# A change to a kernel

A Trainium2 kernel in raw Bass. Each change is traced through the code before it is run; then its result is given, and at the end why.

## The inputs

From the reference program:

~~~python
kernel_name = 'mk_gnn_preln_d4_gnn_r8_c6f7a5'
~~~

The reference program's inputs, by name, type and shape:

~~~text
x: float32 [6250, 96]
src: int32 [200000]
dst: int32 [200000]
edge_attr_32: float32 [200000, 32]
L0_gnn_W_in: float32 [96, 96]
L0_gnn_b_in: float32 [96]
L0_gnn_gcn_W: float32 [3, 96, 96]
L0_gnn_gcn_b: float32 [3, 96]
L0_gnn_W_out: float32 [96, 96]
L0_gnn_b_out: float32 [96]
L1_gnn_W1: float32 [96, 96]
L1_gnn_b1: float32 [96]
L1_gnn_a1: float32 [1]
L1_gnn_W2: float32 [96, 96]
L1_gnn_b2: float32 [96]
L2_gnn_mW1: float32 [128, 96]
L2_gnn_mb1: float32 [96]
L2_gnn_mW2: float32 [96, 96]
L2_gnn_mb2: float32 [96]
L2_gnn_gW1: float32 [128, 96]
L2_gnn_gb1: float32 [96]
L2_gnn_gW2: float32 [96, 1]
L2_gnn_gb2: float32 [1]
L2_gnn_uW1: float32 [192, 96]
L2_gnn_ub1: float32 [96]
L2_gnn_uW2: float32 [96, 96]
L2_gnn_ub2: float32 [96]
L2_gnn_ln_g: float32 [96]
L2_gnn_ln_b: float32 [96]
L3_gnn_qW: float32 [96, 96]
L3_gnn_kW: float32 [96, 96]
L3_gnn_vW: float32 [96, 96]
~~~

## The kernel

This version passes the check below. Parts that the changes do not touch are left out, as marked.

~~~python
from contextlib import ExitStack
import numpy as np
import concourse.bass as bass
from concourse import mybir
F32 = mybir.dt.float32
BF16 = mybir.dt.bfloat16
I32 = mybir.dt.int32
ALU = mybir.AluOpType
ACT = mybir.ActivationFunctionType
AX_X = mybir.AxisListType.X
N = 6250
E = 200000
D = 96
# ... lines 14 to 16 left out
P = 128
TILES = -(-N // P)
# ... lines 19 to 23 left out
CH = 125
STEPS = E // CH
U = 16
# ... lines 27 to 32 stand in the diff
TRASH = P
AROWS = 50 * P
assert AROWS >= N + TRASH
# ... lines 36 to 39 left out
PARTS = 3
HALF = (TILES + 1) // 2
GW = 3 * D
# ... lines 43 to 46 left out
C_ID, C_TRI, C_IOTA = 0, P, 2 * P
C_BEFORE = C_IOTA + GRP * P
C_TRASH = C_BEFORE + P
C_GRP = C_TRASH + 1
# ... lines 51 to 58 stand in the diff
    c[:, C_TRI:C_TRI + P] = np.triu(np.ones((P, P)))
    c[:, C_IOTA:C_IOTA + GRP * P] = np.arange(GRP * P)
    c[:, C_BEFORE:C_BEFORE + P] = np.tril(np.ones((P, P)), -1)
# ... lines 62 to 64 left out
def build(nc, x, src, dst, src_rows, dst_rows, edge_t, consts, weights, bias, gcn_b, scalars, gate_w, mg_edge, out):
    def dram(name, shape, dt=F32):
        return nc.dram_tensor(name, shape, dt, kind="Internal").ap()
    table = dram("table", (NPAD, D))
    table_mg = dram("table_mg", (NPAD, 2 * D))
# ... lines 70 to 77 stand in the diff
    def by_chunk(ap):
        return ap.rearrange("(p s) f -> p s f", p=CH)
    def by_tile(ap):
        return ap.rearrange("(t p) f -> p t f", p=P)
    with ExitStack() as ctx:
        def sb(name, shape, dt=F32):
            return ctx.enter_context(nc.sbuf_tensor(name, shape, dt))
        def ps(name, shape, dt=F32):
            return ctx.enter_context(nc.psum_tensor(name, shape, dt))
        def sem(name):
            return ctx.enter_context(nc.semaphore(name))
# ... lines 89 to 91 left out
        V = sb("V", [P, TILES, D])
        AGG = sb("AGG", [P, TILES, AW])
        G = sb("G", [P, 2, U, GW])
        A = sb("A", [P, 2, U, 2 * D])
        R = sb("R", [CH, 2, U, AW])
        M = sb("M", [CH, U, AW])
        EA = sb("EA", [P, 2, EG, CH])
        keep = sb("keep", [CH, STEPS])
        kp = sb("kp", [CH, 2, U])
        si = [sb(f"si{h}", [CH, U], I32) for h in (0, 1)]
        di = [sb(f"di{h}", [CH, U], I32) for h in (0, 1)]
        ai = [sb(f"ai{h}", [CH, U], I32) for h in (0, 1)]
        vi = [sb(f"vi{h}", [CH, U], BF16) for h in (0, 1)]
        cont = sb("cont", [CH, 1])
# ... lines 106 to 112 stand in the diff
        B = sb("B", [P, len(BIASES) + 3, D])
        gw2 = sb("gw2", [P, D])
        sc = sb("sc", [P, 2])
        BD = sb("BD", [P, EG, 2, D])
        hT = sb("hT", [D, 2, GRP * P])
        deg = sb("deg", [P, TILES])
# ... lines 119 to 125 stand in the diff
        scratch = AGG[:, :, :].rearrange("p t f -> p (t f)")
        dst_i = scratch[0:CH, 0:STEPS].bitcast(I32)
        dst_hi = scratch[0:CH, STEPS:2 * STEPS]
        dst_lo = scratch[0:CH, 2 * STEPS:3 * STEPS]
        OH = M[:, :, :].rearrange("p u f -> p (u f)")[:, 0:2 * GRP * P].rearrange("p (k n) -> p k n", k=2)
        g_flat = G[:, :, :, :].rearrange("p h u f -> p (h u f)")
        a_flat = A[:, :, :, :].rearrange("p h u f -> p (h u f)")
# ... lines 133 to 148 left out
        zeros_bf = a_flat[:, 0:TILES * P // 2].bitcast(BF16)
# ... lines 150 to 152 left out
        krow = V[:, :, :].rearrange("p t f -> p (t f)")[0:CH, 0:2 * U * CH].bitcast(I32).rearrange(
# ... lines 154 to 156 left out
        fill_zeros = g_flat[0:CH, 2304:2304 + FILL_W]
        gmg = [G[0:CH, h, :, 0:2 * D] for h in (0, 1)]
        p_tr = [ps(f"p_tr{k}", [P, 512]) for k in (0, 1)]
# ... lines 160 to 165 stand in the diff
        flags_ready = sem("flags_ready")
        flags_summed = sem("flags_summed")
        flag_ready = sem("flag_ready")
        cleared = sem("cleared")
        adj_cleared = sem("adj_cleared")
        fill_cleared = sem("fill_cleared")
# ... lines 172 to 189 left out
        hT_ready = sem("hT_ready")
        product = sem("product")
        product_used = sem("product_used")
        table_ready = sem("table_ready")
# ... lines 194 to 200 stand in the diff
        open_ready = sem("open_ready")
        edge_landed = [sem(f"edge_landed{h}") for h in (0, 1)]
        edge_product = sem("edge_product")
        edge_added = sem("edge_added")
        gelu_done = sem("gelu_done")
# ... lines 206 to 213 left out
        fill_landed = [sem(f"fill_landed{h}") for h in (0, 1)]
        heads_landed = sem("heads_landed")
        nodes_spread = sem("nodes_spread")
# ... lines 217 to 222 left out
        scattered = [[sem(f"scattered{n}_{a}") for a in range(ACCS)] for n in range(ATTEND + 1)]
# ... lines 224 to 227 left out
        sp_passed = sem("sp_passed")
        block = ctx.enter_context(nc.Block())
        def wait(eng, s, v):
            if not isinstance(v, int) or v > 0:
                eng.wait_ge(s, v)
        def first(i):
            return isinstance(i, int) and i == 0
# ... lines 235 to 246 left out
        def passed(eng, s):
            eng.sem_inc(s, 1)
# ... lines 249 to 255 left out
        def acc_steps(a):
            return len(range(a, U, ACCS))
# ... lines 258 to 261 left out
        def wait_scattered(eng, n, i, h):
            if not first(i):
                for a in range(ACCS):
                    eng.wait_ge(scattered[n][a], i * (32 * acc_steps(a)) + 16 * acc_steps(a) * (h - 1))
        at_batch = lambda i, h: bass.ds(i * (2 * U) + U * h, U)
# ... lines 267 to 269 left out
        def _(sp):
            def load(to, of, slow=False):
                sp.dma_start(to, of, allow_slow_non_contiguous=slow).then_inc(inputs_landed, 16)
            sp.wait_ge(keys_cleared, 4)
            for rows, to in ((src_c, key_s), (dst_c, key_d)):
                sp.dma_start(to[:, LAGS:LAGS + STEPS], rows).then_inc(keys_landed, 16)
                sp.dma_start(to[1:CH, 0:LAGS], rows[0:CH - 1, STEPS - LAGS:STEPS]).then_inc(keys_landed, 16)
                sp.dma_start(to[0:CH - 1, LAGS + STEPS:wide], rows[1:CH, 0:LAGS]).then_inc(keys_landed, 16)
# ... lines 278 to 292 left out
            def clear_sums():
                for a in range(ACCS):
                    sp.dma_start(acc_d[a].rearrange("(p t) f -> p (t f)", p=P),
                                 g_flat[:, 0:AROWS // P * AW]).then_inc(zeros_landed, 16)
            sp.wait_ge(cleared, 2)
            clear_sums()
            def put_table(k, to, of):
                sp.wait_ge(table_ready, k)
# ... lines 301 to 309 stand in the diff
            def sum_pass():
                def body(i, last=False):
                    for h in (0, 1):
                        sp.wait_ge(rows_landed[h], (i + 1) * (16 * U))
# ... lines 314 to 339 stand in the diff
                    if b == 0:
                        put_entries(0)
                    with sp.Fori(max(b * per, 1), (b + 1) * per) as i:
                        put_entries(i)
                for h in (0, 1):
                    sp.wait_ge(entry_stored[h], 16 * U * ITER)
            def load_blocks(n):
                def block_of(d, b):
                    for c, (lo, hi) in enumerate(((0, HALF), (HALF, TILES))):
# ... lines 349 to 353 left out
                if n == 0:
                    sp.wait_ge(adj_cleared, 16 * TILES)
                    sp.wait_ge(parts_ready, 1)
                tiles(sp, block_of, n)
            def scatter_pass(n, fast, stored):
                q = place(n, fast)
                key_rows = src_rows if n == ATTEND else dst_rows
                def lists(h, i):
                    load_src(h, i, lists_landed)
                    if not fast:
                        sp.dma_start(di[h][:, :], dst_c[:, at_batch(i, h)]).then_inc(lists_landed[h], 16)
# ... lines 365 to 377 stand in the diff
                if q:
                    sp.wait_ge(zeros_wanted, q)
                    clear_sums()
                lists(0, 0)
                lists(1, 0)
# ... lines 383 to 399 stand in the diff
                for a, to in enumerate((scratch, g_flat, a_flat)):
                    sp.dma_start(to[:, 0:TILES * AW].rearrange("p (t f) -> p t f", t=TILES),
# ... lines 402 to 428 left out
        def _(pool):
            pool.memset(g_flat, 0.0).then_inc(cleared, 1)
            pool.memset(a_flat[:, 0:TILES * P // 2], 0.0).then_inc(cleared, 1)
            def gather(to, of, at, s):
                pool.indirect_dma_start(out=to, out_offset=None, in_=of,
                                        in_offset=bass.IndirectOffsetOnAxis(ap=at, axis=0)).then_inc(s, 16)
            def scatter_some(to, of, at, last, s):
                pool.indirect_dma_start(out=to, out_offset=bass.IndirectOffsetOnAxis(ap=at, axis=0), in_=of,
                                        in_offset=None, bounds_check=last, oob_is_err=False).then_inc(s, 16)
# ... lines 438 to 444 stand in the diff
                            gather(G[0:CH, h, j, 0:2 * D], table_mg, si[h][:, j:j + 1], rows_landed[h])
                pool.wait_ge(table_stored, 16 * 2)
                turns(pool, body)
                for h in (0, 1):
                    pool.wait_ge(sums_stored[h], 16 * ITER)
                for t in range(TILES):
                    gather(AGG[:, t, 0:MW], run_m, ends[:, t:t + 1], ends_landed)
            def store_adjacency():
                pool.wait_ge(adj_cleared, 16 * TILES)
                with pool.Fori(0, ITER) as i:
# ... lines 455 to 460 left out
            def scatter_pass(n, fast, stored):
                q = place(n, fast)
                def gathers(h, i):
                    if not first(i):
                        pool.wait_ge(gathered_used[h], i + q * ITER)
                    pool.wait_ge(lists_landed[h], (i + (q * ITER + 1)) * (16 if fast else 32))
                    passed(pool, pool_passed)
                    of = table if n < CONVS else table_mg if n == GATE else table_q
# ... lines 469 to 472 left out
                def scatters(h, i):
                    pool.wait_ge(comb_ready, i * 2 + (1 + h + q * 2 * ITER))
                    passed(pool, pool_passed)
                    for j in range(U):
                        a = j % ACCS
                        before = i * (32 * acc_steps(a)) + 16 * (h * acc_steps(a) + j // ACCS)
                        if not isinstance(before, int) or before > 0:
                            pool.wait_ge(scattered[n][a], before)
                            passed(pool, pool_passed)
                        pool.indirect_dma_start(out=acc_d[a],
                                                out_offset=bass.IndirectOffsetOnAxis(ap=ai[h][:, j:j + 1], axis=0),
                                                in_=R[:, h, j, :], in_offset=None,
                                                compute_op=ALU.add).then_inc(scattered[n][a], 16)
# ... lines 486 to 495 stand in the diff
                scatters(0, 0)
                with pool.Fori(1, ITER) as i:
# ... lines 498 to 501 left out
                scatters(1, ITER - 1)
# ... lines 503 to 514 left out
        def _(pe):
# ... lines 516 to 520 left out
            at = {}
            def degrees():
                counts = p_e[0][:, 0:TILES]
                def count(i, h, first=False, last=False):
                    pe.wait_ge(onehot_ready, i * 2 + (1 + h))
                    for j in range(U):
                        mm = pe.matmul(counts, lo_bits[h][:, j, :], hi_bits[h][:, j, 0:TILES],
                                       start=first and j == 0, stop=last and j == U - 1)
                    mm.then_inc(onehot_used, 1)
                count(0, 0, first=True)
                count(0, 1)
                with pe.Fori(1, ITER - 1) as i:
                    count(i, 0)
                    count(i, 1)
                count(ITER - 1, 0)
                count(ITER - 1, 1, last=True)
                pe.wait_ge(deg_ready, 1)
                pe.matmul(p_mm[0][:, 0:TILES], C[:, C_TRI:C_TRI + P], deg[:, :], start=True, stop=True)
                pe.matmul(p_mm[1][:, 0:TILES], C[:, C_TRI + P - 1:C_TRI + P].to_broadcast((P, P)), deg[:, :],
                          start=True, stop=True).then_inc(cum_ready, 1)
            def dense(h_in, ws):
                at["stage"] += 1
                pe.wait_ge(nodes_ready, at["stage"])
                def turn(g):
                    k = at["turn"] + g
                    wait(pe, hT_ready, k - 1)
                    for t in range(GRP * g, min(GRP * g + GRP, TILES)):
                        o = (t - GRP * g) * P
                        mm = pe.transpose(p_tr[k % 2][0:D, o:o + P], h_in[:, t, 0:D], ident)
                    mm.then_inc(turned, 1)
                turn(0)
                for g in range(GROUPS):
# ... lines 553 to 555 left out
                    pe.wait_ge(hT_ready, k + 1)
                    for w in ws:
                        wait(pe, product_used, at["mm"] - 1)
                        for t in range(GRP * g, min(GRP * g + GRP, TILES)):
                            o = t - GRP * g
                            mm = pe.matmul(p_mm[at["mm"] % 2][:, o * D:(o + 1) * D],
                                           hT[:, k % 2, o * P:(o + 1) * P], W[:, WEIGHTS.index(w), :],
                                           start=True, stop=True)
                        mm.then_inc(product, 1)
                        at["mm"] += 1
                at["turn"] += GROUPS
            def close():
                for g in range(GROUPS):
                    pe.wait_ge(open_ready, g + 1)
                    wait(pe, product_used, at["mm"] - 1)
                    for t in range(GRP * g, min(GRP * g + GRP, TILES)):
                        o = t - GRP * g
                        mm = pe.matmul(p_mm[at["mm"] % 2][:, o * MW:(o + 1) * MW], OH[:, g % 2, o * P:(o + 1) * P],
                                       R[:, 1, U - 1, 0:MW], start=True, stop=True)
                    mm.then_inc(product, 1)
                    at["mm"] += 1
            def adjacency(n):
                pe.wait_ge(parts_ready, n + 1)
                def tile(d, b):
# ... lines 580 to 585 left out
                    for c, (lo, hi) in enumerate(((0, HALF), (HALF, TILES))):
                        pe.wait_ge(block_landed[b][c], landed)
                        for s in range(lo, hi):
                            mm = pe.matmul(p_e[b][:, 0:PARTS * D], blk[b][:, s * P:(s + 1) * P],
                                           parts[:, s, :, :].rearrange("p k f -> p (k f)"),
                                           start=s == 0, stop=s == TILES - 1)
                        mm.then_inc(block_used, 1)
                tiles(pe, tile, n)
            def edge_products(i, h):
                pe.wait_ge(edge_landed[h], i * 16 + 16)
                for g in range(U // EG):
                    wait(pe, edge_added, i * (2 * U // EG) + (h * U // EG + g - 1))
                    for c in (0, 1):
                        mm = pe.matmul(p_e[2 * (g % 2) + c][0:CH, 0:4 * D], EA[:, h, g, :],
                                       BD[:, 2 * c:2 * c + 2, :, :].rearrange("p a b f -> p (a b f)"),
# ... lines 601 to 610 stand in the diff
                def body(i):
                    for h in (0, 1):
                        if n == GATE:
                            edge_products(i, h)
                        pe.wait_ge(msg_ready, i * 2 + (1 + h + base))
                        wait(pe, comb_ready, i * 2 + (h + base))
                        for j in range(U):
                            mm = pe.matmul(p_c[j // 4][0:CH, (j % 4) * P:(j % 4) * P + width(n)], same[h][:, j, :],
                                           M[:, j, 0:width(n)], start=True, stop=True)
                        mm.then_inc(combined, 1)
                turns(pe, body)
            def way(fast):
# ... lines 623 to 643 left out
                dense(AGG, ["L2_gnn_mW2"])
                dense(H, ["uW1_x"])
                dense(V, ["uW1_a"])
                dense(T, ["L2_gnn_uW2"])
                dense(H, ["L3_gnn_qW", "L3_gnn_kW", "L3_gnn_vW"])
                scatter_pass(ATTEND, fast)
# ... lines 650 to 655 stand in the diff
                at["root"] += 1
                act.wait_ge(root_wanted, at["root"])
                act.activation(st[:, 1, :], st[:, 0, :], ACT.Sqrt).then_inc(root_ready, 1)
            def dense(n_w=1):
                for g in range(GROUPS):
                    k = at["turn"]
                    act.wait_ge(turned, k + 1)
                    if g >= 2:
                        act.wait_ge(product, at["mm"] + (g - 1) * n_w)
                    cols = min(GRP, TILES - GRP * g) * P
                    act.activation(hT[:, k % 2, 0:cols], p_tr[k % 2][0:D, 0:cols], ACT.Copy).then_inc(hT_ready, 1)
                    at["turn"] += 1
                at["mm"] += n_w * GROUPS
            def gate(i, h):
                act.wait_ge(logit_ready, i * 2 + (1 + h))
                act.activation(small[:, 1, 0:U], small[:, 0, 0:U], ACT.Sigmoid, bias=sc[0:CH, 1:2]
                               ).then_inc(gate_ready, 1)
# ... lines 673 to 683 stand in the diff
                base = place(n, fast) * 2 * ITER
                def body(i):
                    for h in (0, 1):
                        if n == GATE:
                            act.wait_ge(edge_added, i * (2 * U // EG) + (h + 1) * (U // EG))
                            act.activation(gmg[h], gmg[h], ACT.Gelu).then_inc(gelu_done, 1)
                            gate(i, h)
                        if n == ATTEND:
                            act.wait_ge(score_ready, i * 2 + (1 + h))
                            act.activation(M[:, :, D:AW], small[:, 1, :].rearrange("p (u e) -> p u e", u=U),
                                           ACT.Exp).then_inc(exp_ready, 1)
                        act.wait_ge(combined, i * 2 + (1 + h + base))
                        wait_scattered(act, n, i, h)
                        for k in range(U // 4):
                            cp = act.activation(R[:, h, 4 * k:4 * k + 4, 0:width(n)],
                                                p_c[k][0:CH, :].rearrange("p (u f) -> p u f", u=4)[:, :, 0:width(n)],
                                                ACT.Copy)
                        cp.then_inc(comb_ready, 1)
# ... lines 702 to 713 stand in the diff
                root()
                root()
# ... lines 716 to 736 left out
                act.activation(T[:, :, :], T[:, :, :], ACT.Gelu).then_inc(gelu_nodes, 1)
# ... lines 738 to 744 left out
        def _(dve):
            at = {}
# ... lines 747 to 755 left out
            dve.memset(key_d[:, LAGS:LAGS + STEPS], 0).then_inc(keys_cleared, 1)
            dve.memset(key_d[:, LAGS + STEPS:wide], 1 << 30).then_inc(keys_cleared, 1)
            dve.memset(BD[:, :, :, :], 0.0).then_inc(bd_cleared, 1)
# ... lines 759 to 768 left out
            dve.tensor_tensor(flags[:, 2:3], flags[:, 0:1], flags[:, 1:2], ALU.add).then_inc(flags_ready, 1)
            dve.wait_ge(flags_summed, 1)
            dve.tensor_copy(flag[:, :], p_mm[0][:, 0:1]).then_inc(flag_ready, 1)
# ... lines 772 to 826 left out
            def rsqrt(plus):
                at["root"] += 1
                dve.tensor_scalar(st[:, 0, :], st[:, 0, :], plus, None, ALU.add).then_inc(root_wanted, 1)
                dve.wait_ge(root_ready, at["root"])
                dve.reciprocal(st[:, 2, :], st[:, 1, :])
                dve.drain()
                dve.tensor_tensor(st[:, 1, :], st[:, 2, :], st[:, 2, :], ALU.mult)
                dve.drain()
                dve.tensor_tensor(st[:, 1, :], st[:, 1, :], st[:, 0, :], ALU.mult)
                dve.drain()
                dve.tensor_scalar(st[:, 1, :], st[:, 1, :], -0.5, 1.5, ALU.mult, ALU.add)
# ... lines 838 to 847 stand in the diff
                            dve.wait_ge(onehot_used, i * 2 + (h - 1))
                        dve.tensor_tensor(lo_bits[h][:, :, :],
                                          dst_lo[:, at_batch(i, h)].unsqueeze(2).to_broadcast([CH, U, P]),
                                          C[0:CH, C_IOTA:C_IOTA + P].unsqueeze(1).to_broadcast([CH, U, P]),
                                          ALU.is_equal)
                        dve.tensor_tensor(hi_bits[h][:, :, 0:TILES],
                                          dst_hi[:, at_batch(i, h)].unsqueeze(2).to_broadcast([CH, U, TILES]),
                                          C[0:CH, C_IOTA:C_IOTA + TILES].unsqueeze(1).to_broadcast([CH, U, TILES]),
                                          ALU.is_equal).then_inc(onehot_ready, 1)
                turns(dve, onehots)
                dve.wait_ge(onehot_used, 2 * ITER)
                dve.tensor_copy(deg[:, :], p_e[0][:, 0:TILES]).then_inc(deg_ready, 1)
                dve.drain()
                dve.tensor_copy(st[:, 0, :], deg[:, :])
                dve.tensor_scalar(has_in[:, :], deg[:, :], 0.0, None, ALU.is_gt)
                dve.drain()
                rsqrt(1.0)
# ... lines 865 to 873 stand in the diff
                dve.tensor_tensor(st[:, 3, :], st[:, 3, :], p_mm[0][:, 0:TILES], ALU.add)
                dve.drain()
                dve.tensor_scalar(ends[:, :], st[:, 3, :], -1.0, 0.0, ALU.add, ALU.max)
# ... lines 877 to 883 stand in the diff
                dve.drain()
                dve.tensor_scalar(st[:, 3, :], st[:, 3, :], 1.0 / D, None, ALU.mult)
                dve.drain()
                dve.tensor_tensor(to[:, :, :], of[:, :, :], per_node(st[:, 3, :]), ALU.subtract)
                dve.drain()
                dve.tensor_tensor(tmp[:, :, :], to[:, :, :], to[:, :, :], ALU.mult)
                dve.drain()
                dve.tensor_reduce(st[:, 0, :], tmp[:, :, :], AX_X, ALU.add)
# ... lines 892 to 901 left out
            def dense(tos, ready=False):
                if ready:
                    dve.sem_inc(nodes_ready, 1)
                for g in range(GROUPS):
                    for to in tos:
                        dve.wait_ge(product, at["mm"] + 1)
                        n_t = min(GRP, TILES - GRP * g)
                        dve.tensor_copy(to[:, GRP * g:GRP * g + n_t, 0:D],
                                        p_mm[at["mm"] % 2][:, 0:n_t * D].rearrange("p (t f) -> p t f", t=n_t)
                                        ).then_inc(product_used, 1)
                        at["mm"] += 1
                dve.drain()
            def add_feature(ap, name):
# ... lines 915 to 921 stand in the diff
                    dve.drain()
                    if k < PARTS - 1:
# ... lines 924 to 926 left out
                dve.sem_inc(parts_ready, 1)
                def tile(d, b):
                    dve.wait_ge(block_used, d * 2 + (n * TILES * 2 + 2))
                    dve.tensor_reduce(AGG[:, bass.ds(d, 1), 0:D].rearrange("p o f -> p (o f)"),
                                      p_e[b][:, 0:PARTS * D].rearrange("p (k f) -> p f k", k=PARTS), AX_X,
# ... lines 932 to 938 stand in the diff
                        rows = G[0:CH, h, EG * g + 2 * c:EG * g + 2 * c + 2, 0:2 * D]
                        add = dve.tensor_tensor(
# ... lines 941 to 947 stand in the diff
                dve.tensor_reduce(small[:, 0, 0:U], M[:, :, 0:D], AX_X, ALU.add).then_inc(logit_ready, 1)
                dve.wait_ge(gate_ready, i * 2 + (1 + h))
                dve.tensor_tensor(M[:, :, 0:D], hid[:, :, 0:D],
                                  small[:, 1, 0:U].unsqueeze(2).to_broadcast([CH, U, D]), ALU.mult)
                return dve.tensor_copy(M[:, :, D:MW], small[:, 1, 0:U].unsqueeze(2))
            def sum_pass():
# ... lines 954 to 961 stand in the diff
                            if j == 0:
                                wait(dve, sums_stored[h], i * 16)
                            op = dve.scalar_tensor_tensor(out=R[:, h, j, 0:MW], in0=before, scalar=kp[:, h, j:j + 1],
                                                          in1=M[:, j, 0:MW], op0=ALU.mult, op1=ALU.add)
                        op.then_inc(sums_ready[h], 1)
                turns(dve, body)
                def open_nodes(g):
                    if g >= 2:
                        dve.wait_ge(product, at["mm"] - 1)
                    dve.tensor_scalar(OH[:, g % 2, :], C[0:CH, C_IOTA:C_IOTA + GRP * P], lastg[:, g:g + 1],
                                      open_c[:, 0:1], ALU.is_equal, ALU.mult).then_inc(open_ready, 1)
# ... lines 973 to 978 left out
                for g in range(GROUPS):
                    if g + 1 < GROUPS:
                        open_nodes(g + 1)
                    dve.wait_ge(product, at["mm"] + 1)
                    n_t = min(GRP, TILES - GRP * g)
                    to = AGG[:, GRP * g:GRP * g + n_t, 0:MW]
                    dve.tensor_tensor(to, to, p_mm[at["mm"] % 2][:, 0:n_t * MW].rearrange("p (t f) -> p t f", t=n_t),
                                      ALU.add).then_inc(product_used, 1)
                    at["mm"] += 1
                dve.drain()
            def leaders(n, fast, i, h):
                q = place(n, fast)
                key = si[h] if n == ATTEND else di[h]
                dve.wait_ge(lists_landed[h], (i + (q * ITER + 1)) * (16 if fast else 32))
                dve.wait_ge(krow_landed[h], i * 16 + (q * ITER * 16 + 16))
                if not first(i):
                    dve.wait_ge(comb_ready, i * 2 + (h - 1 + q * 2 * ITER))
# ... lines 996 to 999 left out
                dve.tensor_tensor(stmp, same[h],
                                  C[0:CH, C_BEFORE:C_BEFORE + CH].unsqueeze(1).to_broadcast([CH, U, CH]), ALU.mult)
                dve.drain()
                dve.tensor_reduce(small[:, 2, 0:U], stmp, AX_X, ALU.max)
                dve.tensor_scalar(small[:, 3, 0:U], key[:, :], C[0:CH, C_TRASH:C_TRASH + 1], -1.0, ALU.subtract,
                                  ALU.mult)
                dve.drain()
                dve.tensor_tensor(small[:, 2, 0:U], small[:, 2, 0:U], small[:, 3, 0:U], ALU.mult)
                dve.drain()
# ... lines 1009 to 1015 stand in the diff
                        dve.drain()
                        dve.scalar_tensor_tensor(out=row, in0=G[0:CH, h, j - 1, D:3 * D] if j else carry,
                                                 scalar=kp[:, h, j:j + 1], in1=row, op0=ALU.mult, op1=ALU.add)
                    dve.drain()
                    dve.tensor_copy(carry, G[0:CH, h, U - 1, D:3 * D])
                q, k, v = (G[0:CH, h, :, c * D:(c + 1) * D] for c in range(3))
                dve.tensor_tensor(M[:, :, 0:D], q, k, ALU.mult)
# ... lines 1023 to 1032 left out
            def scatter_pass(n, fast):
                q = place(n, fast)
                if fast:
                    dve.wait_ge(nodes_spread, 16 * 2 * TILES)
# ... lines 1037 to 1040 left out
                def body(i):
                    for h in (0, 1):
                        leaders(n, fast, i, h)
                        dve.wait_ge(gathered[n][h], (i + 1) * (16 * U * (2 if n == ATTEND and not fast else 1)))
                        wait(dve, combined, i * 2 + (h + q * 2 * ITER))
# ... lines 1046 to 1052 stand in the diff
                        dve.sem_inc(msg_ready, 1)
                        dve.sem_inc(gathered_used[h], 1)
                turns(dve, body)
                dve.wait_ge(acc_landed, 16 * ACCS * (q + 1))
                for part in (g_flat, a_flat):
                    dve.tensor_tensor(scratch, scratch, part[:, 0:TILES * AW], ALU.add)
# ... lines 1059 to 1061 left out
            def way(fast):
                at.update(mm=0, root=0, table=0)
                def convolution(n, bias_name):
# ... lines 1065 to 1072 left out
                    dve.tensor_tensor(agg, agg, T[:, :, :], ALU.add)
                    dve.drain()
                    dve.tensor_tensor(agg, agg, per_node(dinv[:, :]), ALU.mult)
                    dve.drain()
                    add_feature(agg, bias_name)
                    dve.drain()
                def add_to_x(of):
                    dve.tensor_tensor(X[:, :, :], X[:, :, :], of, ALU.add)
# ... lines 1081 to 1087 stand in the diff
                dve.drain()
                dve.tensor_scalar(H[:, :, :], T[:, :, :], 0.0, None, ALU.max).then_inc(nodes_ready, 1)
                if not fast:
                    dve.memset(R[:, :, :, :], 0.0)
                for n in range(3):
                    convolution(n, str(n))
                    dve.scalar_tensor_tensor(out=H[:, :, :], in0=agg, scalar=0.0, in1=H[:, :, :], op0=ALU.max,
                                             op1=ALU.add).then_inc(nodes_ready, 1)
# ... lines 1096 to 1103 left out
                dve.scalar_tensor_tensor(out=H[:, :, :], in0=agg, scalar=0.0, in1=T[:, :, :], op0=ALU.max,
                                         op1=ALU.add).then_inc(nodes_ready, 1)
# ... lines 1106 to 1113 left out
                add_feature(V[:, :, :], "L2_gnn_gb1").then_inc(table_ready, 1)
# ... lines 1115 to 1144 left out
                dve.sem_inc(table_ready, 1)
# ... lines 1146 to 1156 left out
                dve.tensor_tensor(X[:, :, :], X[:, :, :], agg, ALU.add).then_inc(out_ready, 1)
# ... lines 1158 to 1190 left out
~~~

## The check

Each version is built for the chip and then run in the instruction-level simulator with its race detector on. The run must end, and the outputs must be finite and agree with the reference within bounds. A version can fail by a data race, a semaphore race, a deadlock, NaN or inf, wrong values, a read of memory that it has not written, or a refusal by the build. The simulator fills memory that was never written with NaN and refuses most reads of bytes that still belong to an earlier tile.

## Change 1, to the kernel above

~~~diff
--- before.py
+++ after.py
@@ -27,6 +27,8 @@
 ITER = STEPS // (2 * U)
 assert CH * STEPS == E and ITER * 2 * U == STEPS
 EG = 4
+BANKS = 8
+assert U == 2 * BANKS
 MW = D + 1
 AW = D + HEADS
 ACCS = 3
@@ -51,8 +53,7 @@
 C_W = C_GRP + GROUPS
 CONVS = 5
 GATE, ATTEND = CONVS, CONVS + 1
-FILL_DMAS = 25
-FILL_W = STEPS // FILL_DMAS * D
+FILL_W = STEPS // ITER * 2 * D
 def shape_constants():
     c = np.zeros((P, C_W), np.float32)
     c[:, C_ID:C_ID + P] = np.eye(P)
@@ -70,8 +71,7 @@
     table_q = dram("table_q", (NPAD, D))
     table_kv = dram("table_kv", (NPAD, 2 * D))
     run_m = dram("run_m", (E, MW))
-    fill_k = dram("fill_k", (E, D))
-    fill_v = dram("fill_v", (E, D))
+    fill_kv = dram("fill_kv", (2 * E, D))
     adj = dram("adj", (TILES << DHI, 1), BF16)
     adj_v = adj.rearrange("(d p s n) o -> d p (s n o)", d=TILES, p=P, n=P)
     acc_d = [dram(f"acc{a}", (AROWS, AW)) for a in range(ACCS)]
@@ -106,7 +106,7 @@
         heads = sb("heads", [CH, 1], I32)
         flags = sb("flags", [CH, 4])
         flag = sb("flag", [P, 1], I32)
-        starts = sb("starts", [P, TILES], I32)
+        starts = sb("starts", [P, 2, TILES], I32)
         small = sb("small", [CH, 4, U * HEADS])
         C = sb("C", [P, C_W])
         W = sb("W", [D, len(WEIGHTS), D])
@@ -119,7 +119,7 @@
         dinv = sb("dinv", [P, TILES])
         has_in = sb("has_in", [P, TILES])
         ends = sb("ends", [P, TILES], I32)
-        st = sb("st", [P, 6, TILES])
+        st = sb("st", [P, 5, TILES])
         lastg = sb("lastg", [CH, GROUPS])
         open_c = sb("open_c", [CH, 1])
         nxt = sb("nxt", [CH, 1], I32)
@@ -160,6 +160,7 @@
         p_mm = [ps(f"p_mm{k}", [P, 512]) for k in (0, 1)]
         p_c = [*p_tr, *p_mm]
         p_e = [ps(f"p_e{k}", [P, 512]) for k in range(4)]
+        p_h = [*p_e, *p_tr, *p_mm]
         inputs_landed = sem("inputs_landed")
         keys_cleared = sem("keys_cleared")
         keys_landed = sem("keys_landed")
@@ -194,7 +195,7 @@
         table_stored = sem("table_stored")
         idx_landed = [sem(f"idx_landed{h}") for h in (0, 1)]
         rows_landed = [sem(f"rows_landed{h}") for h in (0, 1)]
-        rows_used = [sem(f"rows_used{h}") for h in (0, 1)]
+        hidden_ready = sem("hidden_ready")
         sums_ready = [sem(f"sums_ready{h}") for h in (0, 1)]
         sums_stored = [sem(f"sums_stored{h}") for h in (0, 1)]
         ends_landed = sem("ends_landed")
@@ -301,9 +302,12 @@
                 sp.dma_start(by_tile(to), of).then_inc(table_stored, 16)
             def load_src(h, i, s):
                 sp.dma_start(si[h][:, :], src_c[:, at_batch(i, h)]).then_inc(s[h], 16)
-            def load_edges(h, i):
+            def load_edges(h, i, fast):
                 if not first(i):
-                    sp.wait_ge(edge_added, i * 8 + (4 * h - 4))
+                    if fast:
+                        sp.wait_ge(edge_product, i * 2 + (h - 1))
+                    else:
+                        sp.wait_ge(edge_added, i * 8 + (4 * h - 4))
                 passed(sp, sp_passed)
                 sp.dma_start(EA[:, h, :, :], edge_t[:, bass.ds(i * (2 * U // EG) + (U // EG) * h, U // EG), :]
                              ).then_inc(edge_landed[h], 16)
@@ -314,26 +318,26 @@
                         passed(sp, sp_passed)
                         if not last:
                             load_src(h, i + 1, idx_landed)
-                            load_edges(h, i + 1)
+                            load_edges(h, i + 1, True)
                         sp.wait_ge(sums_ready[h], i + 1)
                         passed(sp, sp_passed)
                         sp.dma_start(by_chunk(run_m)[:, at_batch(i, h), :], R[:, h, :, 0:MW]
                                      ).then_inc(sums_stored[h], 16)
                 for h in (0, 1):
                     load_src(h, 0, idx_landed)
-                    load_edges(h, 0)
+                    load_edges(h, 0, True)
                 with sp.Fori(0, ITER - 1) as i:
                     body(i)
                 body(ITER - 1, last=True)
             def store_adjacency():
-                for d in range(TILES):
-                    sp.dma_start(adj_v[d, :, 0:TILES * P], zeros_bf).then_inc(adj_cleared, 16)
+                fill_columns = by_chunk(fill_kv).rearrange("p s f -> p (s f)")
                 def put_entries(i):
                     for h in (0, 1):
                         wait(sp, entry_stored[h], i * (16 * U))
                         passed(sp, sp_passed)
                         sp.dma_start(ai[h][:, :], entry[:, at_batch(i, h)]).then_inc(entry_landed[h], 16)
                         sp.dma_start(vi[h][:, :], count_v[:, at_batch(i, h)]).then_inc(entry_landed[h], 16)
+                    sp.dma_start(fill_columns[:, bass.ds(i * FILL_W, FILL_W)], fill_zeros).then_inc(fill_cleared, 16)
                 per = LCOLS // (2 * U)
                 for b in range(STEPS // LCOLS):
                     sp.wait_ge(entries_ready, b + 1)
@@ -365,13 +369,12 @@
                     sp.dma_start(krow[:, h, :, :], key_rows[at_batch(i, h), :].unsqueeze(0).to_broadcast((CH, U, CH))
                                  ).then_inc(krow_landed[h], 16)
                     if n == GATE:
-                        load_edges(h, i)
+                        load_edges(h, i, False)
                 def fill(h, i):
                     wait(sp, gathered_used[h], i)
                     passed(sp, sp_passed)
-                    for c, of in enumerate((fill_k, fill_v)):
-                        sp.dma_start(G[0:CH, h, :, (1 + c) * D:(2 + c) * D], by_chunk(of)[:, at_batch(i, h), :]
-                                     ).then_inc(fill_landed[h], 16)
+                    sp.dma_start(G[0:CH, h, :, D:3 * D], by_chunk(fill_kv.rearrange("(e c) f -> e (c f)", c=2))[:, at_batch(i, h), :]
+                                 ).then_inc(fill_landed[h], 16)
                 sp.wait_ge(table_stored, 16 * stored)
                 if fast:
                     sp.wait_ge(nodes_spread, 16 * 2 * TILES)
@@ -383,17 +386,21 @@
                 if fast:
                     fill(0, 0)
                     fill(1, 0)
-                with sp.Fori(0, ITER - 1) as i:
+                def body(i):
                     for h in (0, 1):
                         sp.wait_ge(gathered[n][h], (i + 1) * (16 * U * (2 if n == ATTEND and not fast else 1)))
                         passed(sp, sp_passed)
                         sp.wait_ge(targets_ready, i * 2 + (1 + h + q * 2 * ITER))
                         passed(sp, sp_passed)
+                        for a in range(ACCS):
+                            wait(sp, scattered[n][a], i * (32 * acc_steps(a)) + 16 * acc_steps(a) * h)
+                            passed(sp, sp_passed)
                         lists(h, i + 1)
                         if fast:
-                            if h:
-                                fill(0, i + 1)
-                                fill(1, i + 1)
+                            fill(h, i + 1)
+                body(0)
+                with sp.Fori(1, ITER - 1) as i:
+                    body(i)
                 for a in range(ACCS):
                     sp.wait_ge(scattered[n][a], 16 * acc_steps(a) * 2 * ITER)
                 sp.wait_ge(comb_ready, 2 * ITER * (q + 1))
@@ -438,7 +445,8 @@
             def sum_pass():
                 def body(i):
                     for h in (0, 1):
-                        wait(pool, rows_used[h], i)
+                        if not first(i):
+                            pool.wait_ge(hidden_ready, i * (2 * BANKS) + (BANKS * (h - 1)))
                         pool.wait_ge(idx_landed[h], i * 16 + 16)
                         passed(pool, pool_passed)
                         for j in range(U):
@@ -486,10 +494,10 @@
                 pool.wait_ge(table_stored, 16 * stored)
                 pool.wait_ge(zeros_landed, 16 * ACCS * (q + 1))
                 if fast:
-                    pool.wait_ge(fill_cleared, 16 * 2 * FILL_DMAS)
+                    pool.wait_ge(fill_cleared, 16 * ITER)
                     for t in range(TILES):
-                        scatter_some(fill_k, V[:, t, :], starts[:, t:t + 1], E - 1, nodes_spread)
-                        scatter_some(fill_v, AGG[:, t, 0:D], starts[:, t:t + 1], E - 1, nodes_spread)
+                        for c, of in enumerate((V, AGG)):
+                            scatter_some(fill_kv, of[:, t, 0:D], starts[:, c, t:t + 1], 2 * E - 1, nodes_spread)
                     gather(carry, table_kv, heads[:, 0:1], heads_landed)
                 gathers(0, 0)
                 gathers(1, 0)
@@ -601,10 +609,24 @@
                                        start=True, stop=True)
                     mm.then_inc(edge_product, 1)
             def sum_pass():
+                pe.wait_ge(hT_ready, at["turn"])
+                pe.wait_ge(product_used, at["mm"])
                 def body(i):
                     for h in (0, 1):
-                        edge_products(i, h)
+                        pe.wait_ge(edge_landed[h], i * 16 + 16)
+                        for k in range(BANKS):
+                            wait(pe, gelu_done, i * (2 * BANKS) + (BANKS * (h - 1) + k + 1))
+                            mm = pe.matmul(p_h[k][0:CH, 0:4 * D], EA[:, h, k // 2, :],
+                                           BD[:, 2 * (k % 2):2 * (k % 2) + 2, :, :].rearrange("p a b f -> p (a b f)"),
+                                           start=True, stop=False)
+                        mm.then_inc(edge_product, 1)
+                        pe.wait_ge(rows_landed[h], (i + 1) * (16 * U))
+                        for k in range(BANKS):
+                            pe.matmul(p_h[k][0:CH, 0:4 * D].rearrange("p (a f) -> p a f", a=2), C[0:CH, C_ID:C_ID + CH],
+                                      G[0:CH, h, 2 * k:2 * k + 2, 0:2 * D], start=False, stop=True
+                                      ).then_inc(hidden_ready, 1)
                 turns(pe, body)
+                pe.wait_ge(gelu_done, 2 * BANKS * ITER)
                 close()
             def scatter_pass(n, fast):
                 base = place(n, fast) * 2 * ITER
@@ -650,6 +672,9 @@
             both_ways(pe, way)
         @block.scalar
         def _(act):
+            act.wait_ge(cleared, 2)
+            for d in range(TILES):
+                act.dma_start(adj_v[d, :, 0:TILES * P], zeros_bf).then_inc(adj_cleared, 16)
             act.wait_ge(inputs_landed, 16 * n_inputs)
             at = {}
             def root():
@@ -673,11 +698,12 @@
             def sum_pass():
                 def body(i):
                     for h in (0, 1):
-                        act.wait_ge(edge_added, i * (2 * U // EG) + (h + 1) * (U // EG))
                         wait(act, sums_ready[h], i)
-                        act.activation(A[0:CH, h, :, :], gmg[h], ACT.Gelu).then_inc(gelu_done, 1)
-                        act.wait_ge(gelu_done, i * 2 + (1 + h))
-                        act.sem_inc(rows_used[h], 1)
+                        for k in range(BANKS):
+                            act.wait_ge(hidden_ready, i * (2 * BANKS) + (BANKS * h + k + 1))
+                            act.activation(A[0:CH, h, 2 * k:2 * k + 2, :],
+                                           p_h[k][0:CH, 0:4 * D].rearrange("p (a f) -> p a f", a=2), ACT.Gelu
+                                           ).then_inc(gelu_done, 1)
                         gate(i, h)
                 turns(act, body)
             def scatter_pass(n, fast):
@@ -702,12 +728,6 @@
                 turns(act, body)
             def way(fast):
                 at.update(turn=0, mm=0, root=0)
-                if fast:
-                    act.wait_ge(cleared, 2)
-                    for of in (fill_k, fill_v):
-                        flat = by_chunk(of).rearrange("p s f -> p (s f)")
-                        for k in range(FILL_DMAS):
-                            act.dma_start(flat[:, k * FILL_W:(k + 1) * FILL_W], fill_zeros).then_inc(fill_cleared, 16)
                 def convolution(n):
                     if not fast:
                         scatter_pass(n, fast)
@@ -838,10 +858,9 @@
                 dve.drain()
                 dve.tensor_tensor(st[:, 2, :], st[:, 2, :], st[:, 1, :], ALU.mult)
                 dve.drain()
-            def degrees(fast):
+            def degrees():
                 dve.wait_ge(zeros_landed, 16 * ACCS)
-                if fast:
-                    dve.wait_ge(adj_cleared, 16 * TILES)
+                dve.wait_ge(adj_cleared, 16 * TILES)
                 def onehots(i):
                     for h in (0, 1):
                         if not first(i):
@@ -865,9 +884,9 @@
                 dve.tensor_copy(dinv[:, :], st[:, 2, :])
                 dve.wait_ge(cum_ready, 1)
                 dve.tensor_copy(st[:, 4, :], p_mm[1][:, 0:TILES])
-                dve.memset(st[:, 5, :], 1.0)
-                dve.drain()
-                dve.tensor_tensor_scan(st[:, 3, :], st[:, 5, :], st[:, 4, :], 0.0, ALU.mult, ALU.add)
+                dve.memset(st[:, 0, :], 1.0)
+                dve.drain()
+                dve.tensor_tensor_scan(st[:, 3, :], st[:, 0, :], st[:, 4, :], 0.0, ALU.mult, ALU.add)
                 dve.drain()
                 dve.tensor_tensor(st[:, 3, :], st[:, 3, :], st[:, 4, :], ALU.subtract)
                 dve.drain()
@@ -877,7 +896,10 @@
                 dve.tensor_scalar(st[:, 4, :], has_in[:, :], 1.0, -float(1 << 22), ALU.subtract, ALU.mult)
                 dve.tensor_tensor(st[:, 3, :], st[:, 3, :], deg[:, :], ALU.subtract)
                 dve.drain()
-                dve.tensor_tensor(starts[:, :], st[:, 3, :], st[:, 4, :], ALU.add)
+                dve.tensor_tensor(st[:, 3, :], st[:, 3, :], st[:, 4, :], ALU.add)
+                dve.drain()
+                for c in (0, 1):
+                    dve.tensor_scalar(starts[:, c, :], st[:, 3, :], 2.0, float(c), ALU.mult, ALU.add)
                 dve.drain()
             def norm(to, of, tmp, finish):
                 dve.tensor_reduce(st[:, 3, :], of[:, :, :], AX_X, ALU.add)
@@ -915,7 +937,7 @@
                 return dve.tensor_tensor(ap, ap, per_feature(name), ALU.add)
             def adjacency(n):
                 if n == 0:
-                    dve.wait_ge(fill_cleared, 16 * 2 * FILL_DMAS)
+                    dve.wait_ge(fill_cleared, 16 * ITER)
                 rest = T[:, :, :]
                 for k in range(PARTS):
                     dve.tensor_copy(parts[:, :, k, :], rest)
@@ -932,7 +954,7 @@
                                       ALU.add).then_inc(adj_used, 1)
                 tiles(dve, tile, n)
                 dve.drain()
-            def hidden(i, h, hid):
+            def add_edges(i, h):
                 for g in range(U // EG):
                     dve.wait_ge(edge_product, i * (2 * U // EG) + (h * U // EG + g + 1))
                     for c in (0, 1):
@@ -941,7 +963,7 @@
                             rows, rows, p_e[2 * (g % 2) + c][0:CH, 0:4 * D].rearrange("p (a f) -> p a f", a=2),
                             ALU.add)
                     add.then_inc(edge_added, 1)
-                dve.wait_ge(gelu_done, i * 2 + (1 + h))
+            def gated(i, h, hid):
                 dve.tensor_tensor(M[:, :, 0:D], hid[:, :, D:2 * D],
                                   gw2[0:CH, :].unsqueeze(1).to_broadcast([CH, U, D]), ALU.mult)
                 dve.drain()
@@ -954,8 +976,9 @@
                 def body(i):
                     for h in (0, 1):
                         dve.tensor_copy(kp[:, h, :], keep[:, at_batch(i, h)])
-                        dve.wait_ge(rows_landed[h], (i + 1) * (16 * U))
-                        hidden(i, h, A[0:CH, h, :, :])
+                        dve.wait_ge(gelu_done, i * (2 * BANKS) + (BANKS * (h + 1)))
+                        dve.drain()
+                        gated(i, h, A[0:CH, h, :, :])
                         for j in range(U):
                             before = R[:, h, j - 1, 0:MW] if j else R[:, 1 - h, U - 1, 0:MW]
                             dve.drain()
@@ -1009,7 +1032,7 @@
                 dve.tensor_tensor(ai[h][:, :], small[:, 2, 0:U], key[:, :], ALU.add).then_inc(targets_ready, 1)
             def attend(i, h, fast):
                 if fast:
-                    dve.wait_ge(fill_landed[h], i * 32 + 32)
+                    dve.wait_ge(fill_landed[h], i * 16 + 16)
                     dve.tensor_copy(kp[:, h, :], keep[:, at_batch(i, h)])
                     for j in range(U):
                         row = G[0:CH, h, j, D:3 * D]
@@ -1046,7 +1069,9 @@
                         if n < CONVS:
                             op = dve.tensor_copy(M[:, :, 0:D], G[0:CH, h, :, 0:D])
                         elif n == GATE:
-                            op = hidden(i, h, gmg[h])
+                            add_edges(i, h)
+                            dve.wait_ge(gelu_done, i * 2 + (1 + h))
+                            op = gated(i, h, gmg[h])
                         else:
                             op = attend(i, h, fast)
                         dve.drain()
@@ -1081,7 +1106,7 @@
                     dve.drain()
                 if fast:
                     find_repeats()
-                degrees(fast)
+                degrees()
                 norm(H, X, V, lambda: relu_nodes(H))
                 dense([T])
                 add_feature(T[:, :, :], "L0_gnn_b_in")
~~~

### Trace

1. Hunks in order.
- `BANKS = 8`; `FILL_W` becomes 1600 // 50 * 2 * 96 = 6144 (STEPS = 1600, ITER = 50).
- DRAM `fill_k`, `fill_v` merge into `fill_kv` (2E, D).
- `starts` becomes [P, 2, TILES]; `st` shrinks to 5 rows.
- `p_h` lists all eight PSUM tensors; `rows_used` is replaced by `hidden_ready`.
- SP: `load_edges` gains a `fast` wait on `edge_product`; the `adj` clear leaves `store_adjacency`; `put_entries` issues the fill clear; `fill` is one DMA; the `scatter_pass` body gains `scattered` waits, `fill(h, i + 1)` and a peeled `body(0)`.
- Pool: waits on `hidden_ready`; `fill_cleared` at 16·ITER; scatters into `fill_kv`.
- PE `sum_pass`: two matmuls per bank in `p_h`.
- ACT: the `adj` clear at the top, on both ways; Gelu per bank out of PSUM; old fill clear removed.
- DVE: `degrees` always waits `adj_cleared`; `st[:, 0]` as ones; doubled `starts`; `hidden` split into `add_edges` and `gated`; `fill_landed` at 16.

2. Fill clear. `by_chunk(fill_kv)` has 3200 rows per partition, 307200 floats = 50 × 6144; i = 0..49 covers it. `fill_cleared` ends at 800 = `16 * ITER`, as Pool and DVE wait. The source is `g_flat[0:CH, 2304:2304+6144]`, ending at 8448; `g_flat` holds 2·16·288 = 9216 floats. The old width was 1600 // 25 · 96 = 6144 as well. `sp.wait_ge(cleared, 2)` comes earlier in SP's stream, so the Pool memset has written the zeros. The DVE wait on `fill_cleared` still precedes the `parts` writes. The placement of the other views of `g_flat` is in left-out lines.

3. `fill_kv` indices. `starts[:, c] = 2·s + c`; nodes without edges get at least 2·2^22, above `2 * E - 1` = 399999 and below 2^24, so exact and skipped. The view `"(e c) f -> e (c f)"` puts K then V of edge e in `G[..., D:3 * D]`, 192 wide on both sides. `nodes_spread` still counts 2·TILES DMAs. `fill_landed[h]` gains 16 per fill; the DVE waits 16, …, 800 for i = 0..49, and fill (h, i+1) waits `gathered_used[h]` ≥ i+1, so one fill per half is in flight. `st[:, 0]` is free after `rsqrt`'s last drain, and no printed line still uses row 5.

4. PE banks in `sum_pass`. Is a bank overwritten before Gelu has read it? The first matmul on bank k waits `gelu_done` ≥ 16i + 8(h−1) + k + 1. For (0,0): −7..0, skipped; entry is covered by `hT_ready` and `product_used`. For (0,1): 1..8, the Gelus of (0,0). For (49,1): 785..792. Each value is the Gelu of bank k in the previous half. ACT waits `hidden_ready` 16i + 8h + k + 1, raised by the second matmul of that bank. Every group has its own bank, 384 of 512 columns, with `start=True` first; the Trainium skill, "PSUM — Partial Sum Buffer", states that matmuls start and complete in program order, so the identity matmul adds onto the edge product. `close()` waits `gelu_done` 800 before it reuses `p_mm`.

5. Inputs of that pass. `EA[:, h]`: `edge_product` gains 1 per half; the load for (i,h) waits 2i + h − 1, which is 1 at (1,0) and 2 at (1,1), the matmuls of (i−1,h). `G[:, h]`: Pool waits `hidden_ready` 16i + 8(h−1), 8 at (1,0) and 16 at (1,1), the last identity matmul of (i−1,h). `A[:, h]`: ACT waits `sums_ready[h]` ≥ i, DVE waits `gelu_done` 16i + 8(h+1). No cycle forms: every wait names an earlier half, or a step of the same half that comes before it. The added `dve.drain()` separates the `kp` copy from its use.

6. SP `scatter_pass` body. At (i,h) it waits `scattered[n][a]` ≥ steps·(32i + 16h), the scatters through the half before (i,h). SP has already passed `targets_ready` of (i,h), and `leaders` waited `comb_ready` of (i−1,h). The awaited scatters need only gathers whose lists were issued earlier in SP's stream; Pool's loop order is in left-out lines. Trips 0 and 1..48 load lists 1..49, as before.

7. The `adj` clear on ACT. It reads `zeros_bf = a_flat[:, 0:TILES * P // 2]`, 3136 floats of `A`, after `cleared` ≥ 2, so the source is written. All 49 DMAs raise `adj_cleared` to 784, and every printed waiter takes the full 784. The clear now runs whichever way is taken. Which later writers of `a_flat` are behind it? DVE `degrees` waits 784 on both ways. ACT's Gelu into `A`, and SP's reload into `a_flat` after a scatter pass, follow DVE work that comes after `degrees()`. Pool's `store_adjacency` and SP's `load_blocks` keep their waits.

8. One DVE block precedes that wait: `if fast: find_repeats()` stands before `degrees()`, and the key comparisons ending in `flags_ready` stand earlier still. Does SP order them? Before the change the clear was issued in `store_adjacency`, with no wait printed before it, so it could also overlap `find_repeats`, which feeds `entries_ready` waited only after the clear. A write by `find_repeats` into `zeros_bf`'s bytes would have spoiled the zeros in the passing version, so those bytes are not its scratch. The views of `a_flat` in lines 133–156 are left out. The key work before the branch also precedes the old clear's reads in time, and the Pool memset of `a_flat[:, 0:3136]` at kernel start is unordered against key loads that wait only `keys_cleared`, so the keys cannot lie in those bytes.

9. The fill clear against `find_repeats`. The old clear started on ACT at the top of `way(True)` and read the same `fill_zeros` bytes with only `cleared` waited, concurrent with `find_repeats`; the new one starts later, after `entries_ready` ≥ 1, and ends before the DVE's wait of 800. The window is narrower. The last clears are issued in `put_entries(49)`, which depends on Pool's `entry_stored`, not on DVE `adjacency(0)`, so that wait can be met.

10. Slow way. `add_edges`, the `gelu_done` wait 2i + 1 + h and `gated` reproduce the old `hidden` instruction for instruction; `load_edges(h, i, False)` keeps the `edge_added` wait.

11. Operands and space. The identity `C[0:CH, C_ID:C_ID + CH]` and `G` are both fp32 on 125 partitions, output fp32 in one bank; ACT may read PSUM. `starts` grows by 196 bytes and `st` shrinks by 196.

12. Weighing. No printed line shows a certain fault. The riskiest new access is PE's reuse of `p_h[k]` while ACT reads the neighbouring banks, closed by `wait(pe, gelu_done, i * (2 * BANKS) + (BANKS * (h - 1) + k + 1))`. Next are the early `adj` clear, closed by `dve.wait_ge(adj_cleared, 16 * TILES)`, and the single fill. A race through a left-out view of `A` or `G` remains possible. The forecast is a pass.

Verdict before the run: it passes the check (chance of passing: 66 in 100).

### Result

The version passed the check.

## Why change 1 passed

A near version failed with a data race:

~~~text
RaceCondition: Single-core race (core 0)
WRITE(M) without proper synchronization with prior op READ(M) which is DVE instruction #2070, but this WRITE is only synchronized with DVE instructions through #2069.
Prior Instruction I-18395 : DVE TensorScalarPtr out=[dt.float32@R_set+1500:[[3200, 125], [1, 97]]] in=[dt.float32@R_set+1400:[[3200, 125], [1, 97]], dt.float32@kp_set+15:[[32, 125], [1, 1]], dt.float32@M_set+1500:[[1600, 125], [1, 97]]] op0=AluOpType.mult reverse0=False op1=AluOpType.add reverse1=False apply_transpose=False is_tensor_scalar_addr=False is_scalar_tensor_tensor=True is_tensor_tensor_scan=False negate_second_output=False  update:S[sums_ready0]++1
[cut]
~~~

From that version to this one:

~~~diff
--- before.py
+++ after.py
@@ -395,5 +395,5 @@
                         for a in range(ACCS):
                             wait(sp, scattered[n][a], i * (32 * acc_steps(a)) + 16 * acc_steps(a) * h)
-                        passed(sp, sp_passed)
+                            passed(sp, sp_passed)
                         lists(h, i + 1)
                         if fast:
@@ -978,4 +978,5 @@
                         dve.tensor_copy(kp[:, h, :], keep[:, at_batch(i, h)])
                         dve.wait_ge(gelu_done, i * (2 * BANKS) + (BANKS * (h + 1)))
+                        dve.drain()
                         gated(i, h, A[0:CH, h, :, :])
                         for j in range(U):
~~~

The version holds at the added `dve.drain()` before `gated(i, h, A[0:CH, h, :, :])` in the DVE's `sum_pass`. Each half ends with a `scalar_tensor_tensor` that reads `in1=M[:, j, 0:MW]` at j = 15 and raises `sums_ready[h]`. The next half's `gated` opens by writing `M[:, :, 0:D]`, which overlaps those bytes.

The near version lacks the drain; the other line that differs only indents a `passed(sp, sp_passed)` in SP's `scatter_pass` and touches neither `M` nor the DVE. Its message names this reader: I-18395 reads `M_set+1500` (15 × 100), 97 wide, and updates `sums_ready0`. The writer is cut from the message; in the code, the next write to `M` after that read is `gated`'s first `tensor_tensor`, in half h = 1. The write is synchronized only through #2069, while the read is #2070.

The `gelu_done` wait does not cover the read. At (0,1) it waits for 16, ACT's Gelus of that half, and ACT's `wait(act, sums_ready[h], i)` is skipped at i = 0. Later it names only half (i−1, h).

In the passing kernel these lines were likely ordered through `edge_added`: the DVE raised it after the loop, ACT's Gelu waited on it, and the DVE waited for `gelu_done`. The change removes that round trip from `sum_pass`.

The deciding rule comes from the message: program order on the DVE does not order a write after an earlier read. The Trainium skill, "VectorE: DVE Perf Modes", reports stale data for a same-engine read after a write and gives no measurement for this direction. The effect on a chip is not run.

The trace in hindsight. The outcome was reached without the deciding risk. Step 5 came nearest, but it missed the write of `M` after the previous half's last read.

Step 5's sentence "The added `dve.drain()` separates the `kp` copy from its use" is true of the drain's place but is not why the drain is needed. The drain at the top of each j trip already stands between that copy and its first use. The added drain guards `M`. Step 12 therefore ranked the `p_h[k]` reuse first and omitted `M`.

The counts in steps 2 to 7 recount correctly. Steps 2, 6, 8 and 9 rested on left-out lines, and step 8 on inference about `find_repeats`. The pass settles those doubts for the simulator only.

To carry over. When a change moves an engine's work to another engine and so removes a semaphore round trip from a DVE loop, check each DVE scratch buffer such as `M`. Its first write in a trip must be separated from the previous trip's last read by a drain, or by a wait that depends on that read.
